# Per-expert splitting of the routing scores on the Vector engine, and later slots for the evictions on the Scalar engine and for the second inverse root on GpSimd

A Trainium2 kernel in raw Bass, reviewed for correctness before it was run.

## The reference

~~~python
import numpy as np
import jax
import jax.numpy as jnp
def _softmax(x, axis=-1):
    return jax.nn.softmax(x, axis=axis)
def _gelu(x):
    return jax.nn.gelu(x, approximate=True)
def _silu(x):
    return jax.nn.silu(x)
def _sigmoid(x):
    return jax.nn.sigmoid(x)
def _layernorm(x, axis=-1, eps=1e-05):
    m = jnp.mean(x, axis=axis, keepdims=True)
    v = jnp.var(x, axis=axis, keepdims=True)
    return (x - m) / jnp.sqrt(v + eps)
def _scatter_add(tgt, idx, src, axis=0):
    return tgt.at[idx].add(src)
def _segment_sum(src, seg, n):
    return jax.ops.segment_sum(src, seg, n)
kernel_name = 'mk_prb_d1_jaxref_r4_88d2cc'
def setup_inputs(seed: int=0):
    np.random.seed(seed)
    _w = jnp.asarray
    def _L0_attn_setup():
        import jax, jax.numpy as jnp
        import numpy as np
        NUM_HEADS = 16
        EPS = float(jnp.finfo(jnp.float32).eps)
        def rms_norm(x, w):
            ms = jnp.mean(x * x, axis=-1, keepdims=True)
            return x * jax.lax.rsqrt(ms + EPS) * w
        key = jax.random.key(seed)
        k = jax.random.split(key, 5)
        B, N, D = (4, 512, 256)
        Dh = D // NUM_HEADS
        return {'x': jax.random.normal(k[0], (B, N, D), dtype=jnp.float32), 'Wq': jax.random.normal(k[1], (D, D), dtype=jnp.float32) * 0.02, 'Wk': jax.random.normal(k[2], (D, D), dtype=jnp.float32) * 0.02, 'Wv': jax.random.normal(k[3], (D, D), dtype=jnp.float32) * 0.02, 'Wo': jax.random.normal(k[4], (D, D), dtype=jnp.float32) * 0.02, 'qn_w': jnp.ones((Dh,), dtype=jnp.float32), 'kn_w': jnp.ones((Dh,), dtype=jnp.float32)}
    _L0_attn_in = _L0_attn_setup()
    def _L0_ffn_setup():
        import jax, jax.numpy as jnp
        import numpy as np
        LN_EPS = 1e-05
        def layer_norm(x, g, b):
            mu = jnp.mean(x, axis=-1, keepdims=True)
            var = jnp.var(x, axis=-1, keepdims=True)
            return (x - mu) / jnp.sqrt(var + LN_EPS) * g + b
        def balanced_assignment(scores):
            T, E = scores.shape
            C = T // E
            taken = jnp.zeros((T,), dtype=bool)
            parts = []
            for e in range(E):
                s = jnp.where(taken, -jnp.inf, scores[:, e])
                _, idx = jax.lax.top_k(s, C)
                parts.append(idx)
                taken = taken.at[idx].set(True)
            return jnp.concatenate(parts)
        key = jax.random.key(seed)
        ks = jax.random.split(key, 4)
        B, S, D, F, E = (4, 512, 256, 1024, 8)
        return {'x': jax.random.normal(ks[0], (B, S, D), dtype=jnp.float32), 'centroids': jax.random.normal(ks[1], (E, D), dtype=jnp.float32) * 0.1, 'ln_g': jnp.ones((D,), dtype=jnp.float32), 'ln_b': jnp.zeros((D,), dtype=jnp.float32), 'w1': jax.random.normal(ks[2], (E, D, F), dtype=jnp.float32) * 0.02, 'b1': jnp.zeros((E, F), dtype=jnp.float32), 'w2': jax.random.normal(ks[3], (E, F, D), dtype=jnp.float32) * 0.02, 'b2': jnp.zeros((E, D), dtype=jnp.float32)}
    _L0_ffn_in = _L0_ffn_setup()
    _d = {'L0_attn_x': _L0_attn_in['x'], 'L0_attn_Wq': _L0_attn_in['Wq'], 'L0_attn_Wk': _L0_attn_in['Wk'], 'L0_attn_Wv': _L0_attn_in['Wv'], 'L0_attn_Wo': _L0_attn_in['Wo'], 'L0_attn_qn_w': _L0_attn_in['qn_w'], 'L0_attn_kn_w': _L0_attn_in['kn_w'], 'L0_ffn_centroids': _L0_ffn_in['centroids'], 'L0_ffn_ln_g': _L0_ffn_in['ln_g'], 'L0_ffn_ln_b': _L0_ffn_in['ln_b'], 'L0_ffn_w1': _L0_ffn_in['w1'], 'L0_ffn_b1': _L0_ffn_in['b1'], 'L0_ffn_w2': _L0_ffn_in['w2'], 'L0_ffn_b2': _L0_ffn_in['b2']}
    _x0 = _d['L0_attn_x']
    _d['L0_attn_x'] = jax.random.normal(jax.random.fold_in(jax.random.key(seed), 1), (16, 512, 256), dtype=_x0.dtype)
    del _x0
    return _d
def reference(L0_attn_x, L0_attn_Wq, L0_attn_Wk, L0_attn_Wv, L0_attn_Wo, L0_attn_qn_w, L0_attn_kn_w, L0_ffn_centroids, L0_ffn_ln_g, L0_ffn_ln_b, L0_ffn_w1, L0_ffn_b1, L0_ffn_w2, L0_ffn_b2):
    def _L0_attn_ref(x, Wq, Wk, Wv, Wo, qn_w, kn_w):
        import jax, jax.numpy as jnp
        import numpy as np
        NUM_HEADS = 16
        EPS = float(jnp.finfo(jnp.float32).eps)
        def rms_norm(x, w):
            ms = jnp.mean(x * x, axis=-1, keepdims=True)
            return x * jax.lax.rsqrt(ms + EPS) * w
        B, N, D = x.shape
        H = NUM_HEADS
        Dh = D // H
        scale = Dh ** (-0.5)
        def proj(W):
            return (x @ W.T).reshape(B, N, H, Dh).transpose(0, 2, 1, 3)
        q = rms_norm(proj(Wq), qn_w)
        k = rms_norm(proj(Wk), kn_w)
        v = proj(Wv)
        scores = jnp.einsum('bhnd,bhmd->bhnm', q, k) * scale
        attn = jax.nn.softmax(scores, axis=-1)
        out = jnp.einsum('bhnm,bhmd->bhnd', attn, v)
        out = out.transpose(0, 2, 1, 3).reshape(B, N, D)
        return out @ Wo.T
    def _L0_ffn_ref(x, centroids, ln_g, ln_b, w1, b1, w2, b2):
        import jax, jax.numpy as jnp
        import numpy as np
        LN_EPS = 1e-05
        def layer_norm(x, g, b):
            mu = jnp.mean(x, axis=-1, keepdims=True)
            var = jnp.var(x, axis=-1, keepdims=True)
            return (x - mu) / jnp.sqrt(var + LN_EPS) * g + b
        def balanced_assignment(scores):
            T, E = scores.shape
            C = T // E
            taken = jnp.zeros((T,), dtype=bool)
            parts = []
            for e in range(E):
                s = jnp.where(taken, -jnp.inf, scores[:, e])
                _, idx = jax.lax.top_k(s, C)
                parts.append(idx)
                taken = taken.at[idx].set(True)
            return jnp.concatenate(parts)
        D = x.shape[-1]
        feat = x.reshape(-1, D)
        T = feat.shape[0]
        E = centroids.shape[0]
        C = T // E
        norm = layer_norm(feat, ln_g, ln_b)
        scores = jax.lax.stop_gradient(norm @ centroids.T)
        sort_by_expert = balanced_assignment(scores)
        routed = feat[sort_by_expert].reshape(E, C, D)
        h = layer_norm(routed, ln_g, ln_b)
        h = jax.nn.gelu(jnp.einsum('ecd,edf->ecf', h, w1) + b1[:, None, :])
        h = jnp.einsum('ecf,efd->ecd', h, w2) + b2[:, None, :]
        out = routed + h
        inv = jnp.zeros((T,), dtype=jnp.int32).at[sort_by_expert].set(jnp.arange(T, dtype=jnp.int32))
        return out.reshape(T, D)[inv].reshape(x.shape)
    x = L0_attn_x
    xn = _layernorm(x, axis=-1)
    x = x + _L0_attn_ref(xn, L0_attn_Wq, L0_attn_Wk, L0_attn_Wv, L0_attn_Wo, L0_attn_qn_w, L0_attn_kn_w) + _L0_ffn_ref(xn, L0_ffn_centroids, L0_ffn_ln_g, L0_ffn_ln_b, L0_ffn_w1, L0_ffn_b1, L0_ffn_w2, L0_ffn_b2)
    return x
_drawn_inputs = setup_inputs
def setup_inputs(seed=0):
    import zlib
    import numpy as np
    out = dict(_drawn_inputs(seed))
    spreads = {'L0_attn_qn_w': (1.0, 0.6),
     'L0_attn_kn_w': (1.0, 0.6),
     'L0_ffn_ln_g': (1.0, 0.2),
     'L0_ffn_ln_b': (0.0, 0.8),
     'L0_ffn_b1': (0.0, 0.43),
     'L0_ffn_b2': (0.0, 0.1)}
    factors = {'L0_attn_Wq': 8.0, 'L0_attn_Wk': 8.0, 'L0_attn_Wv': 8.0, 'L0_attn_Wo': 8.0}
    for name, (base, spread) in spreads.items():
        noise = np.random.default_rng([zlib.crc32(name.encode()), seed]).standard_normal(out[name].shape)
        drawn = base * np.exp(spread * noise) if base else spread * noise
        out[name] = jnp.asarray(drawn.astype(out[name].dtype))
    for name, factor in factors.items():
        out[name] = (out[name] * factor).astype(out[name].dtype)
    return out
~~~

## The kernel before

This version passed the check below.

Parts that the change does not touch are left out, as marked.

~~~python
import numpy as np
import concourse.bass as bass
from concourse import mybir
from contextlib import ExitStack
F32 = mybir.dt.float32
F32R = mybir.dt.float32r
BF16 = mybir.dt.bfloat16
I32 = mybir.dt.int32
U32 = mybir.dt.uint32
ALU = mybir.AluOpType
ACT = mybir.ActivationFunctionType
AX = mybir.AxisListType
B, N, D = 16, 512, 256
H, DH = 16, 16
E, F = 8, 1024
T = B * N
C = T // E
P = 128
NT = T // P
CH = N // P
KD = D // P
NFC = F // P
LN_EPS = 1e-5
RMS_EPS = float(np.finfo(np.float32).eps)
LOWEST = float(np.finfo(np.float32).min)
SCALE = DH ** -0.5
SAFE_BOUND = 60.0
BITS = 3
CAND = 2 ** BITS - 1
LOW_BITS = 14
HIGH_STEPS = (32 - LOW_BITS) // BITS
LOW_STEPS = -(-LOW_BITS // BITS)
STEPS = HIGH_STEPS + LOW_STEPS
UNIT = 2.0 ** (LOW_BITS + 1)
START = -2.0 ** (31 - LOW_BITS) * UNIT
TAKEN = -2.0 ** 21 * UNIT
STEP = [UNIT * 2.0 ** (BITS * i) for i in reversed(range(HIGH_STEPS))] + [2.0 ** (BITS * i) for i in reversed(range(LOW_STEPS))]
PRODUCTS = ((0, 0), (0, 1), (1, 0))
HS = 32
PERIODS = 8
RING = 6
XRING = 10
XB = 3
VW = DH + 1
SCORE_FROM = 2
ROUTE = 32
ROUNDS = STEPS + 1
COLS = NT // PERIODS
HOT = 4
ORDER = ROUTE + (E - 1) * ROUNDS + 2
def build(nc, a, out):
    with ExitStack() as ctx:
        k = {}
        for name, shape, dt in (("ident", [P, P], F32), ("gain", [P, KD], F32), ("offset", [P, KD], F32),
                                ("order_rows", [P, NT], I32), ("eps_ln", [P, CH], F32), ("half", [P, 2 * CH], F32)):
            k[name] = ctx.enter_context(nc.sbuf_tensor(name, shape, dt))
        t, attention = attention_and_routing(nc, a, out, k, ctx)
# ... lines 58 to 73 left out
        with nc.Block() as block:
# ... lines 75 to 78 left out
            block.gpsimd(gpsimd_program)
def scored(at):
    if at == 2 * (B - SCORE_FROM):
        return B - 1
    return SCORE_FROM + at // 2 if at in range(0, 2 * (B - 1 - SCORE_FROM), 2) else None
def routed(at):
    ex, i = divmod(at - ROUTE, ROUNDS)
    return (ex, i) if 0 <= ex < E else (None, None)
# ... lines 87 to 96 left out
def attention_and_routing(nc, a, out, k, ctx):
    x_batch = a["x"].rearrange("b (c p) d -> b p c d", p=P)
    out_batch = out.rearrange("(b c p) d -> b p c d", c=CH, p=P)
    parts_dram = nc.dram_tensor("parts", (2, 2, 2, P, N), F32, kind="Internal").ap()
    shift_dram = nc.dram_tensor("shifts", (2, 32, P), F32, kind="Internal").ap()
    def sb(name, shape, dt=F32):
        return ctx.enter_context(nc.sbuf_tensor(name, shape, dt))
    def sb2(name, shape, dt, later):
        with nc.sbuf_tensor(name, shape, dt) as first:
            pass
        return first, sb(f"{name}_{later[0]}", shape, later[1])
    def ps(name, shape):
        return ctx.enter_context(nc.psum_tensor(name, shape, F32))
    def sem(name):
        return ctx.enter_context(nc.semaphore(name))
# ... lines 112 to 118 left out
    flag_f = sb("flag_f", [1, 1])
    flag = sb("flag", [1, 1], I32)
    eps_rms = sb("eps_rms", [P, 1])
    cent = sb("cent", [P, KD, E])
    centg = sb("centg", [P, KD, 32])
    oc = sb("oc", [P, E])
    xb = [sb(f"xb{i}", [P, CH, D]) for i in range(XB)]
    st = [sb(f"st{i}", [P, CH, 6]) for i in range(2)]
    mv = [sb(f"mv{i}", [P, CH, 2]) for i in range(2)]
# ... lines 128 to 131 left out
    xT_w1 = [sb2(f"xT{2 + i}", [P, KD, N], F32, ("w1", F32R)) for i in range(4)]
    xT = [sb(f"xT{i}", [P, KD, N]) for i in range(XRING) if not 2 <= i < 6]
    xT[2:2] = [first for first, _ in xT_w1]
    sT = sb("sT", [P, CH, 32])
# ... lines 136 to 162 left out
    shf = sb("shf", [32, P])
    scores = sb("scores", [P, E, NT])
    tokens = sb("tokens", [P, NT])
    ones_h = sb("ones_h", [P, P], BF16)
# ... lines 167 to 180 left out
    tie = sb("tie", [P, NT])
    sel = sb("sel", [P, NT], BF16)
    taken = sb("taken", [P, NT])
    sel_last = sb("sel_last", [P, NT], BF16)
    rank_last = sb("rank_last", [P, NT])
    slot = sb("slot", [P, NT])
    slot_i = sb("slot_i", [P, NT], I32)
    slot_div = sb("slot_div", [P, NT], I32)
    slot_p = sb("slot_p", [P, NT])
    slot_t = sb("slot_t", [P, NT])
    iota = sb("iota", [P, P])
    S = [ps(f"S{i}", [P, 2, N]) for i in range(2)]
    pv = ps("pv", [P, N])
    W = [ps(f"W{i}", [P, N]) for i in range(2)]
    R = ps("R", [P, N])
    c_w = {n: sem(f"c_load_{n}") for n in "qkvo"}
    c_const, c_hi, c_lo, c_wq, c_flag, c_gain, c_offb, c_oc, c_ocs, c_dve, c_pool, c_below, c_pv = (
        sem(f"c_{n}") for n in ("const", "hi", "lo", "wq", "flag", "gain", "offb", "oc", "ocs", "dve", "pool", "below", "pv"))
    c_xh = [sem(f"c_xh{m}") for m in range(2)]
    c_x0, c_ssq, c_lg, c_rs = (sem(f"c_{n}") for n in ("x0", "ssq", "lg", "rs"))
    s_x = [sem(f"s_x{i}") for i in range(XB)]
    s_bn, s_mv, s_ve, s_rstd, s_v2, s_rstd2, s_xn, s_turn, s_xT, s_sc, s_sT, s_sm, s_score, s_xh, s_xl = (
        sem(f"s_{n}") for n in ("bn", "mv", "ve", "rstd", "v2", "rstd2", "xn", "turn", "xT", "sc", "sT", "sm", "score", "xh", "xl"))
    s_proj, s_raw, s_sq, s_ssq, s_lg, s_rs, s_rk, s_rsq, s_rq, s_full, s_hi, s_lo = (
        sem(f"s_{n}") for n in ("proj", "raw", "sq", "ssq", "lg", "rs", "rk", "rsq", "rq", "full", "hi", "lo"))
    s_part = {(n, part): sem(f"s_part_{n}_{part}") for n in "qk" for part in ("hi", "lo")}
    s_stack = [sem(f"s_stack{u}") for u in range(2)]
    s_vp, s_v, s_qk, s_exp, s_pv, s_oT, s_rden, s_otok, s_on, s_onh, s_onl, s_wo, s_ao = (
        sem(f"s_{n}") for n in ("vp", "v", "qk", "exp", "pv", "oT", "rden", "otok", "on", "onh", "onl", "wo", "ao"))
    s_out = [sem(f"s_out{i}") for i in range(2)]
    g_mm, g_red, g_neg, g_turn, g_shf, g_shh, g_shl, g_out, g_in = (
        sem(f"g_{n}") for n in ("mm", "red", "neg", "turn", "shf", "shh", "shl", "out", "in"))
    r_split, r_key, r_ge, r_pc, r_cnt, r_dg, r_best, r_ch, r_tie, r_sel, r_rank, r_place, r_last, r_eq, r_hot, r_tok, r_order, r_kept = (
        sem(f"r_{n}") for n in ("split", "key", "ge", "pc", "cnt", "dg", "best", "ch", "tie", "sel", "rank", "place", "last",
                                "eq", "hot", "tok", "order", "kept"))
    land = {n: xT[6 + i][:, 0, :].rearrange("p (d f) -> p d f", d=KD) for i, n in enumerate("qkvo")}
    offb = onf[:, 0:KD * P].rearrange("p (d f) -> p d f", d=KD)
    hot_p, hot_t = ([xT[8 + i // 2][:, i % 2, :].bitcast(BF16) if j == 0 else xT[6 + i // 2][:, i % 2, :].bitcast(BF16)
                     for i in range(HOT)] for j in range(2))
    hot_p, hot_t = ([h.rearrange("p (t q) -> p t q", t=COLS) for h in hs] for hs in (hot_p, hot_t))
    hot_e = [xb[0][:, i, :].bitcast(BF16).rearrange("p (t q) -> p t q", t=COLS) for i in range(2)]
    word = xb[0][:, 0:2, :].rearrange("p c d -> p (c d)").bitcast(I32)
    part = xb[1][:, 0:2, :].rearrange("p c d -> p (c d)").bitcast(I32)
    low = xb[2][:, 0:2, :].rearrange("p c d -> p (c d)").rearrange("p (e t) -> p e t", e=E)
    high_key, low_key = R[:, 5 * NT:6 * NT], R[:, 6 * NT:7 * NT]
    CONSTS = 8
    def load_x(e, m):
        if m >= XB:
            e.wait_ge(s_turn, 2 * (m - XB) + 2)
        e.dma_start(xb[m % XB][:, :, :], x_batch[m]).then_inc(s_x[m % XB], 16)
    def load_first_x(e, half):
        at = slice(2 * half, 2 * half + 2)
        e.dma_start(xb[0][:, at, :], x_batch[0][:, at, :]).then_inc((s_x[0], c_x0)[half], 16)
    def put_part(e, nb, u, n, part):
        i = "qk".index(n)
        done = 2 * (2 * nb + u) + (1 if n == "k" else 2)
        e.wait_ge(s_hi if part == "hi" else s_lo, done)
        if nb and part == "hi" and n == "k":
            e.wait_ge(s_stack[u], 192 * nb)
        e.dma_start(parts_dram[u, i, ("hi", "lo").index(part)],
                    (hi if part == "hi" else lo)[:, i, :].bitcast(F32)).then_inc(s_part[n, part], 16)
    def put_parts(e, nb, u):
        for n in "kq":
            put_part(e, nb, u, n, "hi")
            put_part(e, nb, u, n, "lo")
    def stack_rows(e, u, n, part, r):
        src = parts_dram[u, "qk".index(n), part].rearrange("(p e d) n -> e d p n", e=2, d=DH)
        for h in range(2):
            e.dma_start(stack[n][u][64 * h + DH * r:64 * h + DH * (r + 1), :, :].bitcast(F32),
                        src[h]).then_inc(s_stack[u], 16)
    def get_stack(e, nb, u):
        if nb:
            e.wait_ge(s_qk, HS * (nb - 1) + 16 * u + 16)
        half = 16 * (2 * nb + u + 1)
        e.wait_ge(s_part["k", "hi"], half)
        stack_rows(e, u, "k", 0, 0)
        stack_rows(e, u, "k", 0, 2)
        e.wait_ge(s_part["k", "lo"], half)
        stack_rows(e, u, "k", 1, 1)
        e.wait_ge(s_part["q", "hi"], half)
        stack_rows(e, u, "q", 0, 0)
        stack_rows(e, u, "q", 0, 1)
        e.wait_ge(s_part["q", "lo"], half)
        stack_rows(e, u, "q", 1, 2)
# ... lines 265 to 290 left out
    def sync_program(e, x):
        load_first_x(e, 0)
        for dst, src in ((k["ident"][:, :], a["ident"]), (cent[:, :, :], a["centroids"]),
                         (k["gain"][:, :], a["ln_g"]), (k["offset"][:, :], a["ln_b"]), (qk_row[:, :, :], a["qk_row"]),
                         (tokens[:, :], a["tokens"]), (cand[:, :, :], a["cand"]), (iota[:, :], a["iota"])):
            e.dma_start(dst, src).then_inc(c_const, 16)
        load_x(e, 1)
        e.dma_start(land["o"], a["wo"]).then_inc(c_w["o"], 16)
        load_x(e, 2)
        first_stack(e)
        e.wait_ge(c_flag, 2)
# ... lines 302 to 317 left out
    def turn_x(e, m, d):
# ... lines 319 to 324 left out
        for c in range(CH):
            ins = e.transpose(to[:, c * P:(c + 1) * P], xb[m % XB][:, c, d * P:(d + 1) * P], k["ident"][:, :])
        ins.then_inc(s_turn, 1)
    def score_x(e, m):
# ... lines 329 to 442 left out
    def tensor_program(e, x):
# ... lines 444 to 472 left out
        for b in range(B):
            nb = b + 1
            for kk in range(PERIODS):
# ... lines 476 to 485 left out
                if at:
                    weigh(e, 2 * at - 2)
                    weigh(e, 2 * at - 1)
                if scored(at - 3) is not None:
                    score_x(e, scored(at - 3))
                if at in range(ORDER + 1, ORDER + 5):
                    order_tensor(e, 2 * (at - ORDER) - 2)
# ... lines 493 to 505 left out
                if b and kk in (4, 5):
                    project_o(e, b - 1, kk - 4)
                if scored(at - 1) is not None:
                    turn_x(e, scored(at - 1), 0)
                if scored(at - 2) is not None:
                    turn_x(e, scored(at - 2), 1)
                ex, i = routed(at)
                if ex is not None and (ex < E - 1 or i == 0):
                    route_tensor(e, ex, i)
        weigh(e, 16 * B - 2)
# ... lines 516 to 524 left out
        project_o(e, B - 1, 1)
    def evict_xT(e, m, d):
        e.wait_ge(s_turn, 2 * m + d + 1)
        if m >= XRING:
# ... lines 529 to 551 left out
    def inverse_rms(e, nb, u):
# ... lines 553 to 560 left out
        e.activation(rs[u][:, :], lg[:, :], ACT.Exp, scale=-0.5).then_inc(s_rs, 1)
    def evict_o(e, b, i):
        e.wait_ge(s_wo, 2 * b + i + 1)
        if b:
            e.wait_ge(s_out[i], 16 * b)
        e.activation(ao[i][:, :, :].rearrange("p c d -> p (c d)"), W[i][:, :], ACT.Copy).then_inc(s_ao, 1)
    def put_out(e, b, i):
        e.wait_ge(s_ao, 2 * b + i + 1)
        e.dma_start(out_batch[b][:, 2 * i:2 * i + 2, :], ao[i][:, :, :]).then_inc(s_out[i], 16)
    def softmax(e, n):
        e.wait_ge(s_qk, n + 1)
        if n >= RING:
            e.wait_ge(s_pv, (n - RING) // 2 + 1)
        e.activation(prob[n % RING][:, :, :], S[n % 2][:, :, :], ACT.Exp).then_inc(s_exp, 1)
    def scalar_program(e, x):
        load_first_x(e, 1)
        for n in "kqv":
            e.dma_start(land[n], a[f"w{n}"]).then_inc(c_w[n], 16)
        e.preload_act_table_set("natural_log_exp_and_others")
        for n in "kqv":
            e.wait_ge(c_w[n], 16)
            e.activation(w[n][0][:, :, :], land[n], ACT.Copy).then_inc(c_hi, 1)
        round_first(e, 0)
        keep_first(e, 0)
        e.wait_ge(c_w["o"], 16)
        e.activation(w["o"][0][:, :, :], land["o"], ACT.Copy).then_inc(c_hi, 1)
        load_x(e, 3)
        first_square(e, 1)
        first_inverse_rms(e, 1)
        first_square(e, 0)
        first_inverse_rms(e, 0)
        first_round(e, 1)
        round_first(e, 1)
        first_round(e, 0)
        put_part(e, 0, 0, "q", "hi")
        put_part(e, 0, 0, "q", "lo")
        keep_first(e, 1)
        load_x(e, 4)
        inverse_rms(e, 0, 1)
        for b in range(B):
            nb = b + 1
            for kk in range(PERIODS):
                at = PERIODS * b + kk
                if scored(at - 2) is not None:
                    evict_xT(e, scored(at - 2), 0)
                if scored(at - 3) is not None:
                    evict_xT(e, scored(at - 3), 1)
                    if scored(at - 3) + XB < B:
                        load_x(e, scored(at - 3) + XB)
                if b and kk in (5, 6):
                    evict_o(e, b - 1, kk - 5)
                softmax(e, 4 * at)
                for u in range(2):
                    if nb < B and squares_at(nb, u) + 1 == at:
                        inverse_rms(e, nb, u)
                softmax(e, 4 * at + 1)
                if b and kk in (5, 6):
                    put_out(e, b - 1, kk - 5)
                softmax(e, 4 * at + 2)
                softmax(e, 4 * at + 3)
        x["first_gelus"](e)
        for i in range(2):
            evict_o(e, B - 1, i)
            put_out(e, B - 1, i)
    def moments(e, m):
        e.wait_ge(s_x[m % XB], 16 * (m // XB + 1))
        if m >= 2:
            e.wait_ge(s_mv, m - 1)
        for c in range(CH):
            if m == 0 and c == 2:
                e.wait_ge(c_x0, 16)
            ins = e.bn_stats(st[m % 2][:, c, :], xb[m % XB][:, c, :])
        ins.then_inc(s_bn, 1)
        e.wait_ge(s_bn, m + 1)
        for c in range(CH):
            ins = e.bn_aggr(mv[m % 2][:, c, :], st[m % 2][:, c, :])
        ins.then_inc(s_mv, 1)
        e.wait_ge(s_mv, m + 1)
        if m >= 2:
            e.wait_ge(s_rstd, m - 1)
        e.tensor_scalar(veps[m % 2][:, :], mv[m % 2][:, :, 1], LN_EPS, None, ALU.add).then_inc(s_ve, 1)
    def norm_x(e, m):
        e.wait_ge(s_rstd, m + 1)
        for c in range(CH):
            ins = e.tensor_scalar(xb[m % XB][:, c, :], xb[m % XB][:, c, :], mv[m % 2][:, c, 0:1], rstd[m % 2][:, c:c + 1],
                                  ALU.subtract, ALU.mult)
        ins.then_inc(s_xn, 1)
    def second_variance(e, m):
        i, n = m % 2, 3 * m
        if m >= 2:
            e.wait_ge(s_rstd2, m - 1)
        e.tensor_tensor(var2[i][:, :], rstd[i][:, :], rstd[i][:, :], ALU.mult).then_inc(s_v2, 1)
        e.wait_ge(s_v2, n + 1)
        e.tensor_tensor(var2[i][:, :], var2[i][:, :], mv[i][:, :, 1], ALU.mult).then_inc(s_v2, 1)
        e.wait_ge(s_v2, n + 2)
        e.tensor_scalar(var2[i][:, :], var2[i][:, :], LN_EPS, None, ALU.add).then_inc(s_v2, 1)
    def split_first(e, m):
        for d in range(KD):
            e.wait_ge(c_xh[m], d + 1)
# ... lines 660 to 670 left out
    def keep_score(e, m):
# ... lines 672 to 677 left out
        if m:
            e.wait_ge(s_score, m)
        e.tensor_tensor(sm[:, :, :], sT[:, :, 0:E], rstd2[m % 2][:, :].unsqueeze(2).broadcast_to([P, CH, E]),
                        ALU.mult).then_inc(s_sm, 1)
        e.wait_ge(s_sm, m + 1)
        e.tensor_tensor(scores[:, :, CH * m:CH * (m + 1)].rearrange("p e c -> p c e"), sm[:, :, :],
                        oc[:, :].unsqueeze(1).broadcast_to([P, CH, E]), ALU.add).then_inc(s_score, 1)
    def turn_raw(e, nb, i):
        u, n = i // 2, i % 2
# ... lines 687 to 698 left out
        if n == "k":
            e.wait_ge(s_rk, done + 1)
        else:
            e.wait_ge(s_rq, done + 1)
        if done:
            e.wait_ge(s_lo, 2 * (done - 1) + (1 if n == "k" else 2))
        i = "qk".index(n)
        e.transpose(full[:, i, :], raw[u][:, i, :]).then_inc(s_full, 1)
    def copy_v(e, nb, i):
        e.wait_ge(s_vp, 2 * nb + i + 1)
        if nb >= 2:
            e.wait_ge(s_pv, 16 * (nb - 1))
        e.tensor_copy(v[nb % 2][:, 2 * i:2 * i + 2, :, 0:DH],
                      W[i][:, :].rearrange("p (c h d) -> p c h d", c=2, h=H)).then_inc(s_v, 1)
    def denominators(e, b, q):
        n = 4 * b + q
        e.wait_ge(s_pv, 4 * n + 4)
        if n >= 2:
            e.wait_ge(s_otok, n - 1)
        e.transpose(oT[n % 2][:, :, :].rearrange("p r w -> p (r w)"), pv[:, :]).then_inc(s_oT, 1)
        e.wait_ge(s_oT, n + 1)
        e.reciprocal(rden[n % 2][:, :], oT[n % 2][:, :, DH]).then_inc(s_rden, 1)
    def turn_o(e, b, u):
        n = 2 * b + u
        e.wait_ge(s_otok, 2 * n + 2)
        if n:
            e.wait_ge(s_onl, n)
        e.transpose(onf[:, :], otok[:, :, :].rearrange("p r w -> p (r w)")).then_inc(s_on, 1)
    def shift_vector(e, n):
        for i in range(16):
            p, c = i // 4, i % 4
            e.wait_ge(g_mm, 16 * n + i + 1)
            e.tensor_reduce(mx[:, p, :, c], S[i % 2][:, :, :], AX.X, ALU.max).then_inc(g_red, 1)
        e.wait_ge(g_red, 16 * n + 16)
        e.tensor_scalar(mx[:, :, :, :], mx[:, :, :, :], -1.0, None, ALU.mult).then_inc(g_neg, 1)
        e.wait_ge(g_turn, n + 1)
        e.tensor_copy(shf[:, :], S[0][0:32, 0, 0:P]).then_inc(g_shf, 1)
        e.wait_ge(g_shf, n + 1)
        e.tensor_copy(sh[0][:, :], shf[:, :]).then_inc(g_shh, 1)
        e.wait_ge(g_shh, n + 1)
        e.tensor_tensor(sh[1][:, :], shf[:, :], sh[0][:, :].bitcast(F32), ALU.subtract).then_inc(g_shl, 1)
    def split_scores(e):
        words = scores[:, :, :].rearrange("p e t -> p (e t)")
        e.wait_ge(s_score, B)
        e.tensor_scalar(word, words.bitcast(I32), 31, 1, ALU.arith_shift_right, ALU.logical_shift_right).then_inc(r_split, 1)
        e.wait_ge(r_split, 1)
        e.tensor_tensor(word, word, words.bitcast(I32), ALU.bitwise_xor).then_inc(r_split, 1)
        e.wait_ge(r_split, 2)
        e.tensor_scalar(part, word, LOW_BITS, None, ALU.arith_shift_right).then_inc(r_split, 1)
        e.wait_ge(r_split, 3)
        e.tensor_scalar(words, part, UNIT, None, ALU.mult).then_inc(r_split, 1)
        e.tensor_scalar(word, word, 2 ** LOW_BITS - 1, None, ALU.bitwise_and).then_inc(r_split, 1)
        e.wait_ge(r_split, 5)
        e.tensor_copy(low[:, :, :].rearrange("p e t -> p (e t)"), word).then_inc(r_split, 1)
    def ask(e, ex, i):
        n = STEPS * ex + i
        if i == 0:
            if ex == 0:
                e.wait_ge(r_split, 6)
            else:
                e.wait_ge(r_sel, 2 * ex)
            e.scalar_tensor_tensor(high_key, taken[:, :], TAKEN, scores[:, ex, :], ALU.mult, ALU.add).then_inc(r_key, 1)
            e.memset(best[:, :], START).then_inc(r_key, 1)
            e.wait_ge(r_key, 4 * ex + 2)
        elif i == HIGH_STEPS:
            e.wait_ge(r_best, n)
            e.scalar_tensor_tensor(low_key, high_key, best[:, 0:1], low[:, ex, :], ALU.subtract, ALU.add).then_inc(r_key, 1)
            e.wait_ge(r_key, 4 * ex + 3)
            e.memset(best[:, :], 0.0).then_inc(r_key, 1)
            e.wait_ge(r_key, 4 * ex + 4)
        else:
            e.wait_ge(r_best, n)
        key = high_key if i < HIGH_STEPS else low_key
        e.scalar_tensor_tensor(ge[:, :, :], key.unsqueeze(1).broadcast_to([P, CAND, NT]), best[:, 0:1],
                               cand[:, i, :].unsqueeze(2).broadcast_to([P, CAND, NT]), ALU.subtract, ALU.is_ge).then_inc(r_ge, 1)
        e.wait_ge(r_ge, n + 1)
        e.tensor_reduce(part_cnt[:, :], ge[:, :, :], AX.X, ALU.add).then_inc(r_pc, 1)
    def answer(e, ex, i):
        n = STEPS * ex + i
        e.wait_ge(r_cnt, n + 1)
        e.tensor_scalar(gem[:, :], R[:, 0:CAND], float(C), None, ALU.is_ge, ALU.add, accum_out=digit[:, :]).then_inc(r_dg, 1)
        e.wait_ge(r_dg, n + 1)
        e.scalar_tensor_tensor(best[:, :], digit[:, :], STEP[i], best[:, :], ALU.mult, ALU.add).then_inc(r_best, 1)
    def choose(e, ex):
        n = 3 * ex
        e.wait_ge(r_best, STEPS * (ex + 1))
        e.tensor_scalar(gt[:, :], low_key, best[:, 0:1], None, ALU.is_gt).then_inc(r_ch, 1)
        e.tensor_scalar(eq[:, :], low_key, best[:, 0:1], None, ALU.is_equal).then_inc(r_ch, 1)
        e.wait_ge(r_ch, n + 1)
        e.tensor_reduce(gt_cnt[:, :], gt[:, :], AX.X, ALU.add).then_inc(r_ch, 1)
    def choose_ties(e, ex):
        e.wait_ge(r_tie, ex + 1)
        e.tensor_scalar(need[:, :], R[:, 0:1], -1.0, float(C), ALU.mult, ALU.add).then_inc(r_place, 1)
        e.tensor_tensor_scan(csum[:, 1:1 + NT], R[:, 2 * NT:3 * NT], zero[:, :], 0.0, ALU.add, ALU.add).then_inc(r_place, 1)
        e.wait_ge(r_place, 8 * ex + 2)
        e.tensor_tensor(rank[:, :], R[:, NT:2 * NT], csum[:, 0:NT], ALU.add).then_inc(r_place, 1)
        e.wait_ge(r_place, 8 * ex + 3)
        e.scalar_tensor_tensor(tie[:, :], rank[:, :], need[:, 0:1], eq[:, :], ALU.is_lt, ALU.mult).then_inc(r_place, 1)
        e.wait_ge(r_place, 8 * ex + 4)
        e.tensor_tensor(sel[:, :], gt[:, :], tie[:, :], ALU.add).then_inc(r_sel, 1)
        e.wait_ge(r_sel, 2 * ex + 1)
        e.tensor_tensor(taken[:, :], taken[:, :], sel[:, :], ALU.add).then_inc(r_sel, 1)
    def place(e, ex):
# ... lines 802 to 816 left out
    def place_rest(e):
# ... lines 818 to 826 left out
        e.wait_ge(r_last, 5)
        e.tensor_scalar(slot_div[:, :], slot_i[:, :], P.bit_length() - 1, None, ALU.logical_shift_right).then_inc(r_last, 1)
        e.tensor_scalar(slot_i[:, :], slot_i[:, :], P - 1, None, ALU.bitwise_and).then_inc(r_last, 1)
        e.wait_ge(r_last, 6)
        e.tensor_copy(slot_t[:, :], slot_div[:, :]).then_inc(r_last, 1)
# ... lines 832 to 853 left out
    def vector_program(e, x):
# ... lines 855 to 874 left out
        e.tensor_scalar(flag[:, :], flag_f[:, :], SAFE_BOUND / DH, None, ALU.is_gt).then_inc(c_flag, 1)
        split_first(e, 0)
        moments(e, 1)
        turn_raw(e, 0, 1)
        split_weights(e, "v")
        first_sums(e, 1)
        second_variance(e, 0)
        turn_raw(e, 0, 0)
        norm_x(e, 1)
        first_sums(e, 0)
        turn_back(e, 0, 0, "k")
        turn_raw(e, 0, 3)
        first_rest(e, 1)
        turn_raw(e, 0, 2)
        turn_back(e, 0, 0, "q")
        first_rest(e, 0)
        copy_v(e, 0, 0)
        split_first(e, 1)
        copy_v(e, 0, 1)
        e.wait_ge(c_oc, 1)
        e.tensor_copy(oc[:, :], pv[:, 0:E]).then_inc(c_ocs, 1)
        second_variance(e, 1)
        e.wait_ge(c_ocs, 1)
        keep_score(e, 0)
        sum_squares(e, 0, 1)
        turn_raw(e, 1, 0)
        split_weights(e, "o")
        keep_score(e, 1)
        e.wait_ge(c_flag, 2)
        needed = e.value_load(flag[0:1, 0:1], min_val=0, max_val=1)
        turn_back(e, 0, 1, "k")
        turn_back(e, 0, 1, "q")
        for b in range(B):
            nb = b + 1
            for kk in range(PERIODS):
                at = PERIODS * b + kk
                if kk % 4 == 0:
                    with e.If(needed > 0):
                        shift_vector(e, 2 * b + kk // 4)
                ex, i = routed(at)
                if at == ROUTE:
                    split_scores(e)
                if ex is not None and i == 0 and ex:
                    choose_ties(e, ex - 1)
                if ex is not None and i == 1 and ex:
                    place(e, ex - 1)
                if ex is not None and ex < E - 1:
                    if i:
                        answer(e, ex, i - 1)
                    if i < STEPS:
                        ask(e, ex, i)
                    else:
                        choose(e, ex)
                if ex == E - 1 and i == 0:
                    rest(e)
                if ex == E - 1 and i == 1:
                    place_rest(e)
                if at in range(ORDER, ORDER + 4):
                    order_columns(e, 2 * (at - ORDER))
                for m in (nb, nb + 1):
                    for i in range(4):
                        if m < B and qk_at(m, i) + 1 == at:
                            turn_raw(e, m, i)
                if scored(at) is not None:
                    moments(e, scored(at))
                if scored(at - 1) is not None:
                    norm_x(e, scored(at - 1))
                    second_variance(e, scored(at - 1))
                if scored(at - 3) is not None:
                    keep_score(e, scored(at - 3))
                for u in range(2):
                    if nb < B and squares_at(nb, u) == at:
                        sum_squares(e, nb, u)
                for i in range(2):
                    if nb < B and v_at(nb, i) + 1 == at:
                        copy_v(e, nb, i)
                if b and kk == 1:
                    turn_o(e, b - 1, 1)
                if kk == 5:
                    turn_o(e, b, 0)
                if b and kk == 0:
                    denominators(e, b - 1, 3)
                if kk in (2, 4, 6):
                    denominators(e, b, kk // 2 - 1)
                for u in range(2):
                    if nb < B and back_at(nb, u) == at:
                        turn_back(e, nb, u, "k")
                        turn_back(e, nb, u, "q")
                if at in range(ORDER, ORDER + 4):
                    order_columns(e, 2 * (at - ORDER) + 1)
                if at == ORDER + 4:
                    keep_order(e)
                if nb == B and kk in (3, 4):
                    x["first_w1"](e, 2 * kk - 6)
                    x["first_w1"](e, 2 * kk - 5)
                if nb == B and kk == 5:
                    x["first_moments"](e, 0)
                if nb == B and kk == 6:
                    x["first_scale"](e, 0)
                    x["first_moments"](e, 1)
                if nb == B and kk == 7:
                    for d in range(KD):
                        x["first_affine"](e, d)
                    for d in range(KD):
                        x["split_n"](e, 0, d)
                    x["first_scale"](e, 1)
        denominators(e, B - 1, 3)
        turn_o(e, B - 1, 1)
    def first_power(e, m):
        e.wait_ge(s_ve, m + 1)
        if m >= 2:
            e.wait_ge(s_v2, 3 * (m - 1))
        e.tensor_tensor(rstd[m % 2][:, :], veps[m % 2][:, :], k["half"][:, 0:CH], ALU.pow).then_inc(s_rstd, 1)
    def second_power(e, m):
        e.wait_ge(s_v2, 3 * m + 3)
        if m >= 2:
            e.wait_ge(s_sm, m - 1)
        e.tensor_tensor(rstd2[m % 2][:, :], var2[m % 2][:, :], k["half"][:, 0:CH], ALU.pow).then_inc(s_rstd2, 1)
    def split_x(e, nb):
        src, i = xT[nb % XRING], nb % 2
        e.wait_ge(s_xT, 2 * nb + 2)
        if nb >= 2:
            e.wait_ge(s_vp, 2 * (nb - 1))
        e.tensor_copy(xh[i][:, :, :], src[:, :, :]).then_inc(s_xh, 1)
        e.wait_ge(s_xh, nb - 1)
        for d in range(KD):
            e.tensor_tensor(xl[i][:, d, :], src[:, d, :], xh[i][:, d, :].bitcast(F32), ALU.subtract).then_inc(s_xl, 1)
    def square(e, nb, i):
        u, n = i // 2, i % 2
        e.wait_ge(s_raw, 4 * nb + turn_of(nb, i) + 1)
# ... lines 1005 to 1046 left out
        e.wait_ge(s_on, n + 1)
        if b:
            e.wait_ge(s_wo, 2 * b)
        e.tensor_copy(onh[:, u, :], onf[:, :]).then_inc(s_onh, 1)
        e.wait_ge(s_onh, n + 1)
        e.tensor_tensor(onl[:, u, :], onf[:, :], onh[:, u, :].bitcast(F32), ALU.subtract).then_inc(s_onl, 1)
    def order_tokens(e, i):
        e.wait_ge(r_eq, i + 1)
        if i >= HOT:
            e.wait_ge(r_order, i - HOT + 1)
        e.tensor_tensor(hot_t[i % HOT][:, :, NT:2 * NT], hot_e[i % 2],
                        iota[:, COLS * i:COLS * (i + 1)].unsqueeze(2).broadcast_to([P, COLS, NT]), ALU.mult).then_inc(r_tok, 1)
    def gpsimd_program(e, x):
        e.memset(k["eps_ln"][:, :], LN_EPS)
        e.memset(k["half"][:, :], -0.5).then_inc(c_below, 1)
        for i in range(2):
            e.memset(v[i][:, :, :, :], 1.0)
            ins = e.memset(stack["k"][i][:, :, :].bitcast(F32), 1.0)
        ins.then_inc(c_pool, 1)
        e.wait_ge(c_below, 1)
        first_power(e, 0)
        e.wait_ge(s_xn, 1)
        e.memset(below[:, :], 1.0).then_inc(c_below, 1)
        e.wait_ge(c_below, 2)
        e.affine_select(out=below[:, :], in_=below[:, :], compare_op=ALU.is_ge, fill=0.0,
                        base=-1, pattern=[[1, P]], channel_multiplier=-1).then_inc(c_below, 1)
        first_power(e, 1)
        first_scale_qk(e)
        second_power(e, 0)
        square(e, 0, 3)
        square(e, 0, 2)
        second_power(e, 1)
        scale_qk(e, 0, 1)
        square(e, 1, 0)
        split_qk(e, 0, 1)
        for b in range(B):
            nb = b + 1
            for kk in range(PERIODS):
                at = PERIODS * b + kk
                if scored(at) is not None:
                    first_power(e, scored(at))
                if scored(at - 1) is not None:
                    second_power(e, scored(at - 1))
                for m in (nb, nb + 1):
                    for i in range(4):
                        if m < B and qk_at(m, i) + 1 == at:
                            square(e, m, i)
                if b and kk == 0:
                    divide(e, b - 1, 3)
                    split_o(e, b - 1, 0)
                for u in range(2):
                    if nb < B and squares_at(nb, u) + 1 == at:
                        scale_qk(e, nb, u)
                if nb < B and (back_at(nb, 0) + 1 == at):
                    split_qk(e, nb, 0)
                if kk in (2, 4, 6):
                    divide(e, b, kk // 2 - 1)
                if b and kk == 3:
                    split_o(e, b - 1, 1)
                if b + 2 < B and kk == 5:
                    split_x(e, b + 2)
                if at in range(ORDER, ORDER + 4):
                    order_tokens(e, 2 * (at - ORDER))
                    order_tokens(e, 2 * (at - ORDER) + 1)
                if nb == B and kk in (2, 4):
                    for c in range(CH):
                        x["gather"](e, kk // 2 - 1, c)
                if nb == B and kk == 5:
                    x["scales"](e, 0)
                if nb < B and back_at(nb, 1) == at:
                    split_qk(e, nb, 1)
        split_o(e, B - 1, 0)
        x["scales"](e, 1)
        divide(e, B - 1, 3)
        split_o(e, B - 1, 1)
    def flat(tile):
        return tile[:, :, :].rearrange("p a b -> p (a b)")
    tiles = dict(xT=xT, xb=xb, xh=xh, xl=xl, stack=stack, prob=prob, sq=sq, full=full, hi=hi, lo=lo,
                 act=[later for n in "qk" for _, later in w_act[n]], w1=[later for _, later in xT_w1],
                 nT=[later for _, later in raw_nT], v_hid=v1_hid, prob_hid=[later for _, later in prob_hid],
                 oT_hid=[later for _, later in oT_hid],
                 scores=scores, onh=onh, onl=onl, flat=flat, S=S, pv=pv, W=W, R=R,
                 s_xl=s_xl, s_sc=s_sc, s_vp=s_vp, s_ssq=s_ssq, s_lo=s_lo, s_part=s_part, s_exp=s_exp, s_oT=s_oT, s_wo=s_wo,
                 s_pv=s_pv, s_ao=s_ao, s_out=s_out, s_raw=s_raw, s_full=s_full, s_rsq=s_rsq, r_key=r_key, r_order=r_order,
                 r_kept=r_kept)
    return tiles, dict(sync=sync_program, tensor=tensor_program, scalar=scalar_program, vector=vector_program,
                       gpsimd=gpsimd_program)
def experts(nc, a, out, k, ctx, t):
    U = 2
    UNITS = E * U
    UP = 4
    SPLITS = 4
    G = 4
    def sb(name, shape, dt=F32):
        return ctx.enter_context(nc.sbuf_tensor(name, shape, dt))
    def sem(name):
        return ctx.enter_context(nc.semaphore(name))
    flat = t["flat"]
    w1raw = [t["xT"][d] for d in range(KD)]
    w2raw = [flat(t["xT"][6 + i]) for i in range(2)]
    w1 = [t["w1"][KD * i:KD * (i + 1)] for i in range(2)]
    w2 = [[flat(t[n][i]) for i in range(2)] for n in ("xh", "xl")]
    b1 = sb("b1", [P, E, NFC])
    b2 = [flat(t["scores"])[:, D * i:D * (i + 1)] for i in range(2)]
    order = k["order_rows"]
    g = [flat(t["xb"][1]), flat(t["xb"][2]), flat(t["xT"][8]), flat(t["xT"][9])]
    g = [x.rearrange("p (c d) -> p c d", c=CH) for x in g]
    z = flat(t["sq"]).rearrange("p (c d) -> p c d", c=CH)
# ... lines 1155 to 1401 left out
    def split_n(e, n, d):
# ... lines 1403 to 1406 left out
        elif n:
            for part in t["s_part"].values():
                e.wait_ge(part, 32 * B)
        e.tensor_copy(nT[u][0][:, d, :], nf[:, d, :]).then_inc(f_nh, 1)
        e.wait_ge(f_nh, 2 * n + d + 1)
# ... lines 1412 to 1525 left out
def kernel(**inputs):
# ... lines 1527 to 1551 left out
    for name, v in arrays.items():
        v = np.ascontiguousarray(v)
        maps[f"in_{name}"] = v
        aps[name] = nc.dram_tensor(f"in_{name}", v.shape, mybir.dt.from_np(v.dtype), kind="ExternalInput").ap()
    out = nc.dram_tensor("out", (T, D), F32, kind="ExternalOutput").ap()
# ... lines 1557 to 1560 left out
~~~

## The change

The routing scores were split into a high and a low part for all experts at once, in one burst at the start of routing. The change splits one expert's 64 columns at a time: expert 0 at the start, each of experts 1 to 6 in the seventh round of the expert before it. On the Scalar engine the PSUM evictions move behind the period's first two softmax steps, so that those steps start sooner. On GpSimd `second_power` moves behind most of the attention work of its period, so that it no longer holds up the squares and most of the splits.

~~~diff
--- before.py
+++ after.py
@@ -218,10 +218,10 @@
     hot_p, hot_t = ([xT[8 + i // 2][:, i % 2, :].bitcast(BF16) if j == 0 else xT[6 + i // 2][:, i % 2, :].bitcast(BF16)
                      for i in range(HOT)] for j in range(2))
     hot_p, hot_t = ([h.rearrange("p (t q) -> p t q", t=COLS) for h in hs] for hs in (hot_p, hot_t))
     hot_e = [xb[0][:, i, :].bitcast(BF16).rearrange("p (t q) -> p t q", t=COLS) for i in range(2)]
-    word = xb[0][:, 0:2, :].rearrange("p c d -> p (c d)").bitcast(I32)
-    part = xb[1][:, 0:2, :].rearrange("p c d -> p (c d)").bitcast(I32)
+    word = xb[0][:, 0:2, :].rearrange("p c d -> p (c d)").bitcast(I32).rearrange("p (e t) -> p e t", e=E)
+    part = xb[1][:, 0:2, :].rearrange("p c d -> p (c d)").bitcast(I32).rearrange("p (e t) -> p e t", e=E)
     low = xb[2][:, 0:2, :].rearrange("p c d -> p (c d)").rearrange("p (e t) -> p e t", e=E)
     high_key, low_key = R[:, 5 * NT:6 * NT], R[:, 6 * NT:7 * NT]
     CONSTS = 8
     def load_x(e, m):
@@ -600,22 +600,21 @@
         for b in range(B):
             nb = b + 1
             for kk in range(PERIODS):
                 at = PERIODS * b + kk
-                if scored(at - 2) is not None:
-                    evict_xT(e, scored(at - 2), 0)
-                if scored(at - 3) is not None:
-                    evict_xT(e, scored(at - 3), 1)
-                    if scored(at - 3) + XB < B:
-                        load_x(e, scored(at - 3) + XB)
-                if b and kk in (5, 6):
-                    evict_o(e, b - 1, kk - 5)
                 softmax(e, 4 * at)
                 for u in range(2):
                     if nb < B and squares_at(nb, u) + 1 == at:
                         inverse_rms(e, nb, u)
                 softmax(e, 4 * at + 1)
+                if scored(at - 3) is not None:
+                    evict_xT(e, scored(at - 3), 1)
+                    if scored(at - 3) + XB < B:
+                        load_x(e, scored(at - 3) + XB)
+                if scored(at - 2) is not None:
+                    evict_xT(e, scored(at - 2), 0)
                 if b and kk in (5, 6):
+                    evict_o(e, b - 1, kk - 5)
                     put_out(e, b - 1, kk - 5)
                 softmax(e, 4 * at + 2)
                 softmax(e, 4 * at + 3)
         x["first_gelus"](e)
@@ -736,28 +735,30 @@
         e.wait_ge(g_shf, n + 1)
         e.tensor_copy(sh[0][:, :], shf[:, :]).then_inc(g_shh, 1)
         e.wait_ge(g_shh, n + 1)
         e.tensor_tensor(sh[1][:, :], shf[:, :], sh[0][:, :].bitcast(F32), ALU.subtract).then_inc(g_shl, 1)
-    def split_scores(e):
-        words = scores[:, :, :].rearrange("p e t -> p (e t)")
-        e.wait_ge(s_score, B)
-        e.tensor_scalar(word, words.bitcast(I32), 31, 1, ALU.arith_shift_right, ALU.logical_shift_right).then_inc(r_split, 1)
-        e.wait_ge(r_split, 1)
-        e.tensor_tensor(word, word, words.bitcast(I32), ALU.bitwise_xor).then_inc(r_split, 1)
-        e.wait_ge(r_split, 2)
-        e.tensor_scalar(part, word, LOW_BITS, None, ALU.arith_shift_right).then_inc(r_split, 1)
-        e.wait_ge(r_split, 3)
-        e.tensor_scalar(words, part, UNIT, None, ALU.mult).then_inc(r_split, 1)
-        e.tensor_scalar(word, word, 2 ** LOW_BITS - 1, None, ALU.bitwise_and).then_inc(r_split, 1)
-        e.wait_ge(r_split, 5)
-        e.tensor_copy(low[:, :, :].rearrange("p e t -> p (e t)"), word).then_inc(r_split, 1)
+    def split_scores(e, ex):
+        bits, words, parts = (t[:, ex, :] for t in (word, scores.bitcast(I32), part))
+        if ex == 0:
+            e.wait_ge(s_score, B)
+        e.tensor_scalar(bits, words, 31, 1, ALU.arith_shift_right, ALU.logical_shift_right).then_inc(r_split, 1)
+        e.wait_ge(r_split, 6 * ex + 1)
+        e.tensor_tensor(bits, bits, words, ALU.bitwise_xor).then_inc(r_split, 1)
+        e.wait_ge(r_split, 6 * ex + 2)
+        e.tensor_scalar(parts, bits, LOW_BITS, None, ALU.arith_shift_right).then_inc(r_split, 1)
+        e.wait_ge(r_split, 6 * ex + 3)
+        e.tensor_scalar(scores[:, ex, :], parts, UNIT, None, ALU.mult).then_inc(r_split, 1)
+        e.tensor_scalar(bits, bits, 2 ** LOW_BITS - 1, None, ALU.bitwise_and).then_inc(r_split, 1)
+        e.wait_ge(r_split, 6 * ex + 5)
+        e.tensor_copy(low[:, ex, :], bits).then_inc(r_split, 1)
     def ask(e, ex, i):
         n = STEPS * ex + i
         if i == 0:
             if ex == 0:
                 e.wait_ge(r_split, 6)
             else:
                 e.wait_ge(r_sel, 2 * ex)
+                e.wait_ge(r_split, 6 * ex + 6)
             e.scalar_tensor_tensor(high_key, taken[:, :], TAKEN, scores[:, ex, :], ALU.mult, ALU.add).then_inc(r_key, 1)
             e.memset(best[:, :], START).then_inc(r_key, 1)
             e.wait_ge(r_key, 4 * ex + 2)
         elif i == HIGH_STEPS:
@@ -912,9 +913,9 @@
                     with e.If(needed > 0):
                         shift_vector(e, 2 * b + kk // 4)
                 ex, i = routed(at)
                 if at == ROUTE:
-                    split_scores(e)
+                    split_scores(e, 0)
                 if ex is not None and i == 0 and ex:
                     choose_ties(e, ex - 1)
                 if ex is not None and i == 1 and ex:
                     place(e, ex - 1)
@@ -959,8 +960,10 @@
                 for u in range(2):
                     if nb < B and back_at(nb, u) == at:
                         turn_back(e, nb, u, "k")
                         turn_back(e, nb, u, "q")
+                if routed(at)[1] == 6 and ex < E - 2:
+                    split_scores(e, ex + 1)
                 if at in range(ORDER, ORDER + 4):
                     order_columns(e, 2 * (at - ORDER) + 1)
                 if at == ORDER + 4:
                     keep_order(e)
@@ -1084,10 +1087,8 @@
             for kk in range(PERIODS):
                 at = PERIODS * b + kk
                 if scored(at) is not None:
                     first_power(e, scored(at))
-                if scored(at - 1) is not None:
-                    second_power(e, scored(at - 1))
                 for m in (nb, nb + 1):
                     for i in range(4):
                         if m < B and qk_at(m, i) + 1 == at:
                             square(e, m, i)
@@ -1104,8 +1105,10 @@
                 if b and kk == 3:
                     split_o(e, b - 1, 1)
                 if b + 2 < B and kk == 5:
                     split_x(e, b + 2)
+                if scored(at - 1) is not None:
+                    second_power(e, scored(at - 1))
                 if at in range(ORDER, ORDER + 4):
                     order_tokens(e, 2 * (at - ORDER))
                     order_tokens(e, 2 * (at - ORDER) + 1)
                 if nb == B and kk in (2, 4):
~~~

## The check

The check is the build for the chip, then a run in the instruction-level simulator with its race detector on. The run must end, and the outputs must be finite and agree with the reference within bounds. The ways it can end:

A. it passes
B. a data race: two accesses to the same memory (SBUF, PSUM or DRAM) that nothing orders, a PSUM bank conflict among them
C. a semaphore race: a wait that different increments can meet, or an increment or clear that is not ordered with a wait and can change what the wait sees
D. deadlock or hang: instructions wait on each other for ever, whether the build finds the cycle, the simulator stops, or the run times out
E. NaN or inf turns up in an output or on the way
F. wrong values: finite, but they differ from the reference by more than the check allows
G. a read of memory that was never written or still holds another tile's data, or an access out of bounds
H. the build refuses the kernel: no space, an operand or instruction that the hardware rules do not allow, or a check of the builder such as low-precision accumulation
I. the chip stops the program with an error

## The review, before the run

**Coverage of the split.** `ROUNDS` is 12, so `routed(at)[1] == 6 and ex < E - 2` fires for ex 0 to 5 (periods 38 to 98) and splits experts 1 to 6. Expert 0 is split at `ROUTE`. `ask` runs only for `ex < E - 1`, experts 0 to 6, so none is asked unsplit. Expert 7's `low` is never written, and no visible line reads it. The inner loops rebind `i`, but the test calls `routed(at)` again, and `ex` is not rebound.

**r_split counts.** Each call adds six, and its waits are 6ex+1, +2, +3 and +5. Before split ex+1 begins, `ask(ex, 0)` has waited for `6 * ex + 6`, so 6(ex+1)+1 can only be met by the new call's first instruction. The last wait is 42 = 7 × 6. Only Vector increments `r_split`. The order inside a call is the old one: the bits are masked after the shift that reads them (+3), and the scores are overwritten after the xor that reads them (+2).

**Aliased buffers.** `word`, `part` and `low` lie in `xb[0..2]` and now stay in use until periods 98 to 110.
- The last x batch, 15, is loaded in period 23 and scored in 31. `wait_ge(s_score, B)` at expert 0 still covers its transposes.
- `hot_e` reuses `xb[0]` from period 118, on Vector, after the wait for 42.
- The gathers into `xb[1]` and `xb[2]` come at 122 and 124.
- `b2` overlays `scores`. Every split of an expert now precedes that expert's `ask`, so an `r_key` wait that was late enough for the old reads also covers the new ones.

**Shapes and numerics.** 512 columns are 8 × 64, and the arithmetic per element is unchanged. `scores.bitcast(I32)` is called on the tensor itself, where other visible code bitcasts a slice. If that method is missing, the build stops; this is a small risk.

**second_power.** It still waits for `s_v2` at 3m+3 and `s_sm` at m-1. `keep_score(m)`, which uses the result, comes two periods later. `second_variance` waits only for the power of m-2. The GpSimd work now ahead of it needs work from this period or earlier, none of it waiting on this power. No cycle.

**Scalar order.** Scoring starts only in even periods, so `scored(at - 2)` and `scored(at - 3)` never hold in the same period. Swapping the two evictions therefore changes no order, and `s_xT` still rises in order. `load_x(m + 3)` moves within period a+3, and its `moments` run in a+6. `evict_o` still precedes its `put_out`. W[0] is filled in kk 4 and evicted in kk 5, W[1] one period later.

**Least trusted place: evictions against the Tensor queue.** In period a+3 `score_x(m)` needs `evict_xT(m, 1)`, which now follows `softmax(4at+1)`. That softmax needs `s_qk` ≥ 4at+2. If Tensor issued qk(4at+1) after `score_x`, the two engines would wait on each other for ever.

S has two buffers, and the two `weigh` calls stand together right after the elided start of the period. Issuing qk(4at) and qk(4at+1) there is the natural order. The ring allows both softmaxes: each needs `s_pv` ≥ 2at-2, which the previous period's weighs supply. `softmax(4at+2)` needs weigh(2at-2), which stands ahead of `score_x`.

A second doubt is `turn_x(m, 1)`, which may reuse the bank that `evict_xT(m, 0)` reads in the same period. An order implied only by `s_exp` would now be too weak. The code uses explicit semaphores everywhere visible, so a wait on `s_xT` is likely in the elided lines.

Chances: A 73, B 6, C 2, D 7, E 1, F 2, G 1, H 7, I 1.

Forecast: A

## The result

The version passed the check. It also gave the right result on a Trainium2 chip.

## An earlier try

An earlier version of this change deadlocked:

~~~text
DeadlockException: Deadlock detected!
simulate(): machine quiescent with 23 timeline(s) still parked — deadlock:
  core 0 I-11831: parked on SemWait { wait: SyncWait { sync_type: semaphore, id: 161, ant_name: Some("s_qk"), wait_mode: sem_ge_imm, wait_value: Some(181), wait_reg: None }, receive_overhead_ns: 4 }
  core 0 I-15471: parked on SemWait { wait: SyncWait { sync_type: semaphore, id: 183, ant_name: Some("r_split"), wait_mode: sem_ge_imm, wait_value: Some(12), wait_reg: None }, receive_overhead_ns: 7 }
  core 0 I-15472: parked on DeviceAcquire { device: Engine { engine: DVE, component: WAIT_STAGE }, role: OTHER, parts: DeviceParts { mask: 65535, mode: 0 } }
  core 0 I-15474: parked on DeviceAcquire { device: Engine { engine: DVE, component: WAIT_STAGE }, role: OTHER, parts: DeviceParts { mask: 65535, mode: 0 } }
  core 0 I-15476: parked on DeviceAcquire { device: Engine { engine: DVE, component: WAIT_STAGE }, role: OTHER, parts: DeviceParts { mask: 65535, mode: 0 } }
  core 0 I-15478: parked on DeviceAcquire { device: Engine { engine: DVE, component: WAIT_STAGE }, role: OTHER, parts: DeviceParts { mask: 65535, mode: 0 } }
[cut]
~~~

From that version to this one:

~~~diff
--- before.py
+++ after.py
@@ -955,19 +955,19 @@
                     turn_o(e, b, 0)
                 if b and kk == 0:
                     denominators(e, b - 1, 3)
                 if kk in (2, 4, 6):
                     denominators(e, b, kk // 2 - 1)
                 for u in range(2):
                     if nb < B and back_at(nb, u) == at:
                         turn_back(e, nb, u, "k")
                         turn_back(e, nb, u, "q")
-                if ex is not None and ex < E - 2 and i == 6:
+                if routed(at)[1] == 6 and ex < E - 2:
                     split_scores(e, ex + 1)
                 if at in range(ORDER, ORDER + 4):
                     order_columns(e, 2 * (at - ORDER) + 1)
                 if at == ORDER + 4:
                     keep_order(e)
                 if nb == B and kk in (3, 4):
                     x["first_w1"](e, 2 * kk - 6)
                     x["first_w1"](e, 2 * kk - 5)
                 if nb == B and kk == 5:
~~~

## Which parts matter

Each of these was run through the same check:

- the change without its part at lines 222 to 223 (from `word = xb[0][:, 0:2, :].rearrange("p c d -> p (c d)").bitcast(I32)`) of the kernel before: was refused by the build ("IndexError: too many indices for AP: access pattern is 2-dimensional, but 3 were indexed /   line 69, in vector_program: attention["vector"](e, x) /   line 917, in vector_program: split_scores(e, 0)")

## Why

**The trigger of the later splits decides.** In `vector_program` the pair is read early in the period with `ex, i = routed(at)`. Before the new call, the loops `for i in range(4):` and then `for i in range(2):` bind `i` again. The second one leaves `i` at 1 in every period.

The earlier try tested `ex < E - 2 and i == 6` there, which can never be true. Only `split_scores(e, 0)` was emitted, so `r_split` stopped at 6.

The log fits. `ask(1, 0)` falls in period 32 + 12 = 44 and waits for `6 * ex + 6` = 12, the parked value. The missing increments belong to a call due in period 38, earlier in the same Vector program. So this is not two engines in a circle: Vector waits for instructions that do not exist.

The wait for `s_qk` at 181 is `softmax(180)`, the first of period 45 on Scalar. Tensor increments `s_qk`. That Tensor stood in `route_tensor` at the end of period 44, waiting on Vector, is likely, but its body is left out.

The passing version differs only in `if routed(at)[1] == 6 and ex < E - 2:`. This fires for `ex` 0 to 5 and splits experts 1 to 6. Outside routing the first test is false, so `ex` is not compared while it is None. `ask` runs for experts 0 to 6, so each has its split. `ex < E - 3` would leave expert 6 unsplit and `ask(6, 0)` short of 42 (not run).

**Counts.** Each call adds six to `r_split`, and all come from Vector. Split ex+1 is issued after `ask(ex, 0)` has waited for 6ex+6, so its inner waits can be met only by its own instructions. Inside a call, the wait at `6 * ex + 3` holds the overwrite of the scores and the masking of `bits` behind their earlier readers. The wait at `6 * ex + 5` holds the final copy behind the mask.

**Views.** `word` and `part` must have an expert axis for `t[:, ex, :]`. The run without that part was refused for three indices on a two-dimensional pattern.

**Buffers used longer.** `word` and `part` lie in `xb[0]` and `xb[1]` and were done after the burst. They are now written up to period 98. `wait_ge(s_score, B)` places the first split after the last batch is scored. The visible later uses start in period 118 (`hot_e`) and period 122 (the first gather). The last visible read of `scores` stays in `ask(6, 0)`, period 104, so the place where `b2` may take that memory need not move.

**Scalar and GpSimd moves.** `scored(at - 2)` holds only in even periods and `scored(at - 3)` only in odd ones, so swapping the two evictions keeps the order of `s_xT`. `second_power(m)` stays in the same period, and `keep_score(m)` comes two periods later. Of the second powers, `second_variance(m)` waits for that of m-2 and for no later one.

**Not settled.** No run took the Scalar or GpSimd moves out. The order of the `s_qk` increments on Tensor is in lines left out. The pass shows that no deadlock arises there, but not how much room remains.

## On a chip

The version also gave the right result on a Trainium2 chip, so correctness there does not rest on the simulator alone. The Trainium skill's page "VectorE: DVE Perf Modes" says that back-to-back dependent instructions on that engine can read stale data without a semaphore; the split's waits at 6ex+1, +2, +3 and +5 cover its dependent steps. Whether the reordering saves time is shown by nothing here.

## The review in hindsight

The forecast was right. The step that decided it is "The inner loops rebind `i`, but the test calls `routed(at)` again, and `ex` is not rebound." The earlier try failed on exactly the form that sentence rules out. With the count of experts 1 to 6 and the six increments per call, it closed the wait that had hung.

The worry about `scores.bitcast(I32)` on the tensor itself was fair to raise, and the pass shows that the build accepts it.

The place named for least trust, the evictions against the Tensor queue, caused no failure. The lines needed to close it are left out.

One small slip: the claim that the `moments` of batch m+3 run in a+6 does not hold for the last batch. Batch 12 is scored from period 20 and batch 15 from period 28, which is a+8. It only lengthens the room.

## What to carry to other kernels

When a call is added late in a long unrolled loop body, check that every variable in its condition still holds what was assigned at the top: an inner `for i` silently rebinds it. A condition that is never true emits no instruction; here the sign was a wait whose count fell short by the six increments of the call due before it. Count how often the new call fires and compare the total with the largest wait. When a whole-buffer operation becomes one per slice, check that every view it indexes has that axis.
